# Attention operand stacks regrouped so that the max-score and score matmuls contract over all 128 partitions, with a larger shared SBUF area

A Trainium2 kernel in raw Bass, reviewed for correctness before it was run.

## The reference

~~~python
import numpy as np
import jax
import jax.numpy as jnp
def _softmax(x, axis=-1):
    return jax.nn.softmax(x, axis=axis)
def _gelu(x):
    return jax.nn.gelu(x, approximate=True)
def _silu(x):
    return jax.nn.silu(x)
def _sigmoid(x):
    return jax.nn.sigmoid(x)
def _layernorm(x, axis=-1, eps=1e-05):
    m = jnp.mean(x, axis=axis, keepdims=True)
    v = jnp.var(x, axis=axis, keepdims=True)
    return (x - m) / jnp.sqrt(v + eps)
def _scatter_add(tgt, idx, src, axis=0):
    return tgt.at[idx].add(src)
def _segment_sum(src, seg, n):
    return jax.ops.segment_sum(src, seg, n)
kernel_name = 'mk_hybrid_d1_jaxref_r8_ef69be'
def setup_inputs(seed: int=0):
    np.random.seed(seed)
    _w = jnp.asarray
    def _L0_attn_a_setup():
        import jax, jax.numpy as jnp
        import numpy as np
        NUM_HEADS = 32
        HIDDEN = 256
        HEAD_DIM = HIDDEN // NUM_HEADS
        BATCH = 2
        SEQ = 256
        STD = 0.02
        def _split_heads(x):
            b, s, _ = x.shape
            return x.reshape(b, s, NUM_HEADS, HEAD_DIM).transpose(0, 2, 1, 3)
        key = jax.random.key(seed)
        ks = jax.random.split(key, 9)
        def w(k):
            return jax.random.normal(k, (HIDDEN, HIDDEN), dtype=jnp.float32) * STD
        return {'hidden_states': jax.random.normal(ks[0], (BATCH, SEQ, HIDDEN), dtype=jnp.float32), 'Wq': w(ks[1]), 'bq': jnp.zeros((HIDDEN,), jnp.float32), 'Wk': w(ks[2]), 'bk': jnp.zeros((HIDDEN,), jnp.float32), 'Wv': w(ks[3]), 'bv': jnp.zeros((HIDDEN,), jnp.float32), 'Wo': w(ks[4]), 'bo': jnp.zeros((HIDDEN,), jnp.float32)}
    _L0_attn_a_in = _L0_attn_a_setup()
    def _L0_attn_b_setup():
        import jax, jax.numpy as jnp
        import numpy as np
        B, L, D = (2, 256, 256)
        H, HK = (32, 8)
        HD = D // H
        W = 128
        key = jax.random.key(seed)
        ks = jax.random.split(key, 5)
        s = 1.0 / np.sqrt(D).astype(np.float32)
        return {'x': jax.random.normal(ks[0], (B, L, D), jnp.float32), 'wq': jax.random.normal(ks[1], (D, D), jnp.float32) * s, 'wk': jax.random.normal(ks[2], (D, HK * HD), jnp.float32) * s, 'wv': jax.random.normal(ks[3], (D, HK * HD), jnp.float32) * s, 'wo': jax.random.normal(ks[4], (D, D), jnp.float32) * s}
    _L0_attn_b_in = _L0_attn_b_setup()
    def _L0_ffn_setup():
        import jax, jax.numpy as jnp
        import numpy as np
        def _sparsify_2to4(h):
            B, S, I = h.shape
            g = h.reshape(B, S, I // 4, 4)
            a = jnp.abs(g)
            _, idx = jax.lax.top_k(a, 2)
            pos = jnp.arange(4)
            mask = (pos == idx[..., 0:1]) | (pos == idx[..., 1:2])
            return (g * mask.astype(g.dtype)).reshape(B, S, I)
        key = jax.random.key(seed)
        k1, k2, k3, k4 = jax.random.split(key, 4)
        B, S, H, I = (4, 256, 256, 1024)
        x = jax.random.normal(k1, (B, S, H), dtype=jnp.float32)
        w_gate = jax.random.normal(k2, (H, I), dtype=jnp.float32) / np.sqrt(H)
        w_up = jax.random.normal(k3, (H, I), dtype=jnp.float32) / np.sqrt(H)
        w_down = jax.random.normal(k4, (I, H), dtype=jnp.float32) / np.sqrt(I)
        return {'x': x, 'w_gate': w_gate, 'w_up': w_up, 'w_down': w_down}
    _L0_ffn_in = _L0_ffn_setup()
    _d = {'L0_attn_a_hidden_states': _L0_attn_a_in['hidden_states'], 'L0_attn_a_Wq': _L0_attn_a_in['Wq'], 'L0_attn_a_bq': _L0_attn_a_in['bq'], 'L0_attn_a_Wk': _L0_attn_a_in['Wk'], 'L0_attn_a_bk': _L0_attn_a_in['bk'], 'L0_attn_a_Wv': _L0_attn_a_in['Wv'], 'L0_attn_a_bv': _L0_attn_a_in['bv'], 'L0_attn_a_Wo': _L0_attn_a_in['Wo'], 'L0_attn_a_bo': _L0_attn_a_in['bo'], 'L0_attn_b_wq': _L0_attn_b_in['wq'], 'L0_attn_b_wk': _L0_attn_b_in['wk'], 'L0_attn_b_wv': _L0_attn_b_in['wv'], 'L0_attn_b_wo': _L0_attn_b_in['wo'], 'L0_ffn_w_gate': _L0_ffn_in['w_gate'], 'L0_ffn_w_up': _L0_ffn_in['w_up'], 'L0_ffn_w_down': _L0_ffn_in['w_down']}
    _x0 = _d['L0_attn_a_hidden_states']
    _d['L0_attn_a_hidden_states'] = jax.random.normal(jax.random.fold_in(jax.random.key(seed), 1), (2, 1024, 256), dtype=_x0.dtype)
    del _x0
    return _d
def reference(L0_attn_a_hidden_states, L0_attn_a_Wq, L0_attn_a_bq, L0_attn_a_Wk, L0_attn_a_bk, L0_attn_a_Wv, L0_attn_a_bv, L0_attn_a_Wo, L0_attn_a_bo, L0_attn_b_wq, L0_attn_b_wk, L0_attn_b_wv, L0_attn_b_wo, L0_ffn_w_gate, L0_ffn_w_up, L0_ffn_w_down):
    def _L0_attn_a_ref(hidden_states, Wq, bq, Wk, bk, Wv, bv, Wo, bo):
        import jax, jax.numpy as jnp
        import numpy as np
        NUM_HEADS = 32
        HIDDEN = 256
        HEAD_DIM = HIDDEN // NUM_HEADS
        BATCH = 2
        SEQ = 256
        STD = 0.02
        def _split_heads(x):
            b, s, _ = x.shape
            return x.reshape(b, s, NUM_HEADS, HEAD_DIM).transpose(0, 2, 1, 3)
        scale = 1.0 / jnp.sqrt(jnp.float32(HEAD_DIM))
        q = _split_heads(hidden_states @ Wq + bq)
        k = _split_heads(hidden_states @ Wk + bk)
        v = _split_heads(hidden_states @ Wv + bv)
        scores = jnp.einsum('bhqd,bhkd->bhqk', q, k) * scale
        probs = jax.nn.softmax(scores, axis=-1)
        ctx = jnp.einsum('bhqk,bhkd->bhqd', probs, v)
        b, h, s, d = ctx.shape
        ctx = ctx.transpose(0, 2, 1, 3).reshape(b, s, h * d)
        return ctx @ Wo + bo
    def _L0_attn_b_ref(x, wq, wk, wv, wo):
        import jax, jax.numpy as jnp
        import numpy as np
        B, L, D = (2, 256, 256)
        H, HK = (32, 8)
        HD = D // H
        W = 128
        Bb, Ll, Dm = x.shape
        n_rep = H // HK
        q = (x @ wq).reshape(Bb, Ll, H, HD).transpose(0, 2, 1, 3)
        k = jnp.repeat((x @ wk).reshape(Bb, Ll, HK, HD), n_rep, axis=2).transpose(0, 2, 1, 3)
        v = jnp.repeat((x @ wv).reshape(Bb, Ll, HK, HD), n_rep, axis=2).transpose(0, 2, 1, 3)
        scores = jnp.einsum('bhqd,bhkd->bhqk', q, k) / jnp.float32(np.sqrt(HD))
        i = jnp.arange(Ll)[:, None]
        j = jnp.arange(Ll)[None, :]
        amask = jnp.where((j >= i - W) & (j < i), jnp.float32(-10000000000.0), jnp.float32(0.0))
        attn = jax.nn.softmax(scores + amask[None, None, :, :], axis=-1)
        out = jnp.einsum('bhqk,bhkd->bqhd', attn, v).reshape(Bb, Ll, Dm)
        return out @ wo
    def _L0_ffn_ref(x, w_gate, w_up, w_down):
        import jax, jax.numpy as jnp
        import numpy as np
        def _sparsify_2to4(h):
            B, S, I = h.shape
            g = h.reshape(B, S, I // 4, 4)
            a = jnp.abs(g)
            _, idx = jax.lax.top_k(a, 2)
            pos = jnp.arange(4)
            mask = (pos == idx[..., 0:1]) | (pos == idx[..., 1:2])
            return (g * mask.astype(g.dtype)).reshape(B, S, I)
        h = jax.nn.silu(jnp.einsum('bsh,hi->bsi', x, w_gate)) * jnp.einsum('bsh,hi->bsi', x, w_up)
        h_sparse = _sparsify_2to4(h)
        return jnp.einsum('bsi,ih->bsh', h_sparse, w_down)
    x = L0_attn_a_hidden_states
    x = x + _L0_attn_a_ref(_layernorm(x, axis=-1), L0_attn_a_Wq, L0_attn_a_bq, L0_attn_a_Wk, L0_attn_a_bk, L0_attn_a_Wv, L0_attn_a_bv, L0_attn_a_Wo, L0_attn_a_bo)
    x = x + _L0_ffn_ref(_layernorm(x, axis=-1), L0_ffn_w_gate, L0_ffn_w_up, L0_ffn_w_down)
    x = x + _L0_attn_b_ref(_layernorm(x, axis=-1), L0_attn_b_wq, L0_attn_b_wk, L0_attn_b_wv, L0_attn_b_wo)
    x = x + _L0_ffn_ref(_layernorm(x, axis=-1), L0_ffn_w_gate, L0_ffn_w_up, L0_ffn_w_down)
    return x
_drawn_inputs = setup_inputs
def setup_inputs(seed=0):
    import zlib
    import numpy as np
    out = dict(_drawn_inputs(seed))
    spreads = {'L0_attn_a_bq': (0.0, 0.8),
     'L0_attn_a_bk': (0.0, 0.8),
     'L0_attn_a_bv': (0.0, 0.1),
     'L0_attn_a_bo': (0.0, 0.1)}
    factors = {'L0_attn_a_Wq': 8.0, 'L0_attn_a_Wk': 7.761, 'L0_attn_a_Wv': 4.059}
    for name, (base, spread) in spreads.items():
        noise = np.random.default_rng([zlib.crc32(name.encode()), seed]).standard_normal(out[name].shape)
        drawn = base * np.exp(spread * noise) if base else spread * noise
        out[name] = jnp.asarray(drawn.astype(out[name].dtype))
    for name, factor in factors.items():
        out[name] = (out[name] * factor).astype(out[name].dtype)
    return out
~~~

## The kernel before

This version passed the check below.

Parts that the change does not touch are left out, as marked.

~~~python
from contextlib import ExitStack
import concourse.bass as bass
from concourse import mybir
F32 = mybir.dt.float32
BF16 = mybir.dt.bfloat16
ALU = mybir.AluOpType
ACT = mybir.ActivationFunctionType
AX = mybir.AxisListType
P = 128
BATCH, SEQ, D = 2, 1024, 256
TOKENS = BATCH * SEQ
TILES = TOKENS // P
BT = SEQ // P
DK = D // P
HEADS, HD = 32, 8
KV_HEADS = 8
WINDOW = 128
MASK = -10000000000.0
SCALE = 1.0 / float(HD) ** 0.5
EPS = 1e-5
INNER = 1024
BANK = 512
HALF = SEQ // BANK
GH = 4
GPB = HEADS // GH
GROUPS = BATCH * GPB
PARTS = 3
Q_PART = (0, 0, 1, 1, 0, 2)
K_PART = (0, 1, 0, 1, 2, 0)
ROWS = HD * len(Q_PART)
MROW = ROWS + 8
KEYROWS = MROW + PARTS
PAR = 64
UNITS = HALF * BT
CHUNKS = GH * BT
CPH = CHUNKS // HALF
PRING = 4
VW = 32
def masked_blocks(unit):
    qh, kt = divmod(unit, BT)
    return [(kind, kt + kind - qh * (BANK // P)) for kind in (0, 1)
            if kt + kind < BT and (kt + kind) // (BANK // P) == qh]
MASKED_UNITS = [u for u in range(UNITS) if masked_blocks(u)]
MPG = len(MASKED_UNITS)
def hybrid_kernel(nc, x_in, wq_a, bq_a, wk_a, bk_a, wv_a, bv_a, wo_a, bo_a,
                  wq_b, wk_b, wv_b, wo_b, w_gate, w_up, w_down, out):
    ctx = ExitStack()
    with ctx:
        def sb(name, shape, dt=F32):
            return ctx.enter_context(nc.sbuf_tensor(name, shape, dt))
        def sem(name):
            return ctx.enter_context(nc.semaphore(name))
        def dram(name, shape, dt):
            return nc.dram_tensor(name, shape, dt, kind="Internal").ap()
        q_stacks = dram("q_stacks", (GROUPS, GH, ROWS, SEQ), BF16)
        k_stacks = dram("k_stacks", (GROUPS, GH, ROWS, SEQ), BF16)
        k_stacks_b = dram("k_stacks_b", (GROUPS, ROWS, SEQ), BF16)
        q_stacks_b = dram("q_stacks_b", (GROUPS, GH, ROWS, SEQ), BF16)
        max_rows = dram("max_rows", (2, HALF, 2, PARTS, GH // 2 * BANK), BF16)
        ctx_rows = [dram(f"ctx_rows{a}", (GROUPS, GH, VW, SEQ), F32) for a in range(2)]
        inv_rows = [dram(f"inv_rows{a}", (BATCH, HEADS, SEQ), F32) for a in range(2)]
        x = sb("x", [P, TILES, D])
        xn = sb("xn", [P, BT, D])
        xnT = sb("xnT", [P, DK, TOKENS])
        stats = sb("stats", [P, BT, 6])
        mv = sb("mv", [P, BT, 2])
        std = sb("std", [P, BT])
        rstd = sb("rstd", [P, BT])
        eps = sb("eps", [P, 1])
        ident = sb("ident", [P, P])
        ident_bf = sb("ident_bf", [P, P], BF16)
        wqkvo = [sb(f"wqkvo{i}", [P, DK, D]) for i in range(4)]
        wqo_b = [sb(f"wqo_b{i}", [P, DK, D]) for i in range(2)]
        wkv_b = [sb(f"wkv_b{i}", [P, DK, KV_HEADS * HD]) for i in range(2)]
        wg = sb("wg", [P, DK, INNER])
        wu = sb("wu", [P, DK, INNER])
        wd = sb("wd", [P, INNER // P, D])
        bqk = sb("bqk", [P, 2, DK])
        bv_rows = sb("bv_rows", [P, D])
        bo_rows = sb("bo_rows", [P, D])
        band = sb("band", [P, 2, 2 * P])
        band_out = sb("band_out", [P, 2, 2 * P])
        vsb = sb("vsb", [P, GROUPS, BT, GH * HD])
        mneg = sb("mneg", [P, HALF, CPH])
        mband = sb("mband", [P, HALF, CPH])
        mrest = sb("mrest", [P, HALF, CPH])
        mres1 = sb("mres1", [P, HALF, CPH])
        mres2 = sb("mres2", [P, HALF, CPH])
        nought = sb("nought", [P, HALF, CPH])
        mparts = sb("mparts", [P, HALF, 2, PARTS, CPH // 2], BF16)
        mT = sb("mT", [CPH * PARTS, HALF, P], BF16)
        sums = sb("sums", [P, BATCH, 2 * P])
        isums = sb("isums", [P, BATCH, 2 * P])
        area = sb("area", [P, 20480])
        top = [0]
        def carve(n_bytes, shape, dt):
            size = 4 if dt == F32 else 2
            n = 1
            for s in shape:
                n *= s
            a = top[0]
            top[0] += n * size // 4
            v = area[:, a:top[0]]
            if dt != F32:
                v = v.bitcast(dt)
            names = "abcd"[:len(shape)]
            return v.rearrange("p (" + " ".join(names) + ") -> p " + " ".join(names),
                               **{names[i]: shape[i] for i in range(len(shape))})
        stack_max = carve(0, [2, 2, 2, SEQ], BF16)
        stack = carve(0, [2, 2, 2, SEQ], BF16)
        vaug = carve(0, [2, BT, GH, VW], F32)
        probs = carve(0, [PRING, GH, BANK], F32)
        ctx_sb = carve(0, [HALF, BANK], F32)
        parts = ctx_top = None
        attention_top = top[0]
        top[0] = attention_top - HALF * BANK - PRING * GH * BANK
        parts = carve(0, [2, PARTS, SEQ], BF16)
        resid = carve(0, [2, BANK], F32)
        top[0] = attention_top - HALF * BANK - PRING * GH * BANK
        ctxn = carve(0, [2, DK, BANK], F32)
        inv = carve(0, [2, DK, BANK], F32)
        top[0] = 0
        hid = carve(0, [2, INNER // P, BANK], F32)
        gated = carve(0, [2, BANK], F32)
        mag = carve(0, [4, BANK], F32)
        wins = carve(0, [6, BANK], BF16)
        tally = carve(0, [4, BANK], BF16)
        tally2 = carve(0, [4, BANK], BF16)
        assert top[0] <= 20480 and attention_top <= 20480, (top[0], attention_top)
        psum = ctx.enter_context(nc.psum_tensor("psum", [P, 8, BANK], F32))
        T_BANK = psum[:, 7, :].bitcast(BF16)
        PV_BANK = 6
        x_loaded = [sem(f"x_loaded{b}") for b in range(BATCH)]
        w_loaded = [sem("wa_loaded"), sem("wb_loaded")]
        wf_loaded = sem("wf_loaded")
        bias_loaded = sem("bias_loaded")
        stacks_stored = sem("stacks_stored")
        max_loaded = [sem(f"max_stack_loaded{i}") for i in range(2)]
        st_loaded = [sem(f"stack_loaded{i}") for i in range(2)]
        mrow_stored = sem("mrow_stored")
        mrow_loaded = sem("mrow_loaded")
        ctx_stored = sem("ctx_stored")
        sums_loaded = sem("sums_loaded")
        inv_stored = sem("inv_stored")
        ctx_loaded = [sem(f"ctx_loaded{i}") for i in range(2)]
        out_stored = sem("out_stored")
        const_ready = sem("const_ready")
        area_set = sem("area_set")
        ln_stats, ln_mv, ln_sd, ln_rstd, ln_xn = (sem(s) for s in ("ln_stats", "ln_mv", "ln_sd", "ln_rstd", "ln_xn"))
        ln_tr, ln_evac = sem("ln_tr"), sem("ln_evac")
        proj_ready, hi_done, rest_done, mid_done, lo_done = (
            sem(s) for s in ("proj_ready", "hi_done", "rest_done", "mid_done", "lo_done"))
        v_ready, v_done = sem("v_ready"), sem("v_done")
        vaug_ready = sem("vaug_ready")
        max_ready, max_used = sem("max_ready"), sem("max_used")
        cols_ready, split_done, mparts_ready = sem("cols_ready"), sem("split_done"), sem("mparts_ready")
        mT_ready, mT_copied = sem("mT_ready"), sem("mT_copied")
# ... lines 158 to 165 left out
        QUARTERS = [
# ... lines 167 to 169 left out
        PCH = [2 * len(q) for q in QUARTERS]
        PBASE = [0, BATCH * PCH[0]]
        VCH = [BT // 2, 1]
        VBASE = [0, BATCH * VCH[0]]
        SD = 16 * len(Q_PART)
        NQ = [len(q) for q in QUARTERS]
        QBASE = [0, BATCH * NQ[0]]
        w_a = [[wqkvo[0], wqkvo[1], wqkvo[2], wqkvo[3]], [wqo_b[0], wkv_b[0], wkv_b[1], wqo_b[1]]]
        STACK_DMAS = 64
# ... lines 179 to 182 left out
        def _(sp):
            for b in range(BATCH):
                sp.dma_start(x[:, b * BT:(b + 1) * BT, :],
                             x_in[b].rearrange("(t p) d -> p t d", p=P)).then_inc(x_loaded[b], 16)
            for w, src in zip(wqkvo, (wq_a, wk_a, wv_a, wo_a)):
                sp.dma_start(w[:], src.rearrange("(k p) n -> p k n", p=P)).then_inc(w_loaded[0], 16)
            for i, src in enumerate((bq_a, bk_a)):
                sp.dma_start(bqk[:, i, :], src.rearrange("(m p) -> p m", p=P),
                             allow_slow_non_contiguous=True).then_inc(bias_loaded, 16)
            for dst, src in ((bv_rows, bv_a), (bo_rows, bo_a)):
                sp.dma_start(dst[:], src.rearrange("(o d) -> o d", o=1).to_broadcast((P, D))).then_inc(bias_loaded, 16)
            for w, src in zip((*wqo_b, *wkv_b), (wq_b, wo_b, wk_b, wv_b)):
                sp.dma_start(w[:], src.rearrange("(k p) n -> p k n", p=P)).then_inc(w_loaded[1], 16)
            for w, src in ((wg, w_gate), (wu, w_up)):
                sp.dma_start(w[:], src.rearrange("(k p) n -> p k n", p=P)).then_inc(wf_loaded, 16)
            sp.dma_start(wd[:].rearrange("p (h r) n -> p h r n", h=2),
                         w_down.rearrange("(h p r) n -> p h r n", h=2, r=4)).then_inc(wf_loaded, 16)
            def store_stacks(a, b):
                for j, (w, m, rows) in enumerate(QUARTERS[a]):
                    n = QBASE[a] + b * NQ[a] + j
                    sp.wait_ge(lo_done, PBASE[a] + b * PCH[a] + 2 * j + 2)
                    for blk, part in enumerate((Q_PART, K_PART)[w]):
                        if a == 1 and w == 1:
                            dst = k_stacks_b[b * GPB:(b + 1) * GPB, blk * HD:(blk + 1) * HD, :]
                        else:
                            stacks = ((q_stacks, k_stacks), (q_stacks_b, None))[a][w]
                            g0 = b * GPB + m * (P // HD // GH)
                            dst = stacks[g0:g0 + P // HD // GH, :, blk * HD:(blk + 1) * HD, :]
                        sp.dma_start(dst, parts[0:rows, n % 2, part, :]).then_inc(stacks_stored, 16)
            def load_stack(a, g, buf, dst, done):
                for par in range(2):
                    lo = PAR * par
                    qs = (q_stacks, q_stacks_b)[a]
                    sp.dma_start(dst[lo:lo + ROWS, buf, 0, :, :],
                                 qs[g, par::2].rearrange("a r t -> r a t")).then_inc(done, 16)
                    if a == 0:
                        sp.dma_start(dst[lo:lo + ROWS, buf, 1, :, :],
                                     k_stacks[g, par::2].rearrange("a r t -> r a t")).then_inc(done, 16)
                    else:
                        sp.dma_start(dst[lo:lo + ROWS, buf, 1, 0, :], k_stacks_b[g]).then_inc(done, 16)
            def load_max_stack(a, g, buf):
                if not isinstance(g, int) or g >= 2 or a:
                    sp.wait_ge(max_ready, CHUNKS * (GROUPS * a + g - 1))
                load_stack(a, g, buf, stack_max, max_loaded[buf])
            def load_st_stack(a, g, buf):
                if not isinstance(g, int) or g >= 2 or a:
                    sp.wait_ge(st_ready, GH * UNITS * (GROUPS * a + g - 1))
                load_stack(a, g, buf, stack, st_loaded[buf])
            def move_max(a, g, buf, qh):
                n = HALF * (GROUPS * a + g) + qh
                sp.wait_ge(mT_copied, n + 1)
                if not isinstance(g, int) or n >= 4:
                    sp.wait_ge(mrow_loaded, 32 * (n - 3))
                sp.dma_start(max_rows[buf, qh].rearrange("a c (i t) -> (a c i) t", t=P),
                             mT[:, qh, :]).then_inc(mrow_stored, 16)
                sp.wait_ge(mrow_stored, 16 * (n + 1))
                for par in range(2):
                    lo = PAR * par + MROW
                    sp.dma_start(stack[lo:lo + PARTS, buf, 0, :, qh * BANK:(qh + 1) * BANK],
                                 max_rows[buf, qh, par].rearrange("c (i t) -> c i t", i=GH // 2)
                                 ).then_inc(mrow_loaded, 16)
            def store_ctx(a, g, qh):
                sp.wait_ge(ctx_copied, HALF * (GROUPS * a + g) + qh + 1)
                sp.dma_start(ctx_rows[a][g, :, :, qh * BANK:(qh + 1) * BANK], ctx_sb[:, qh, :]).then_inc(ctx_stored, 16)
            def group(a, g, buf, first=False, ahead=2):
                if ahead >= 2:
                    load_max_stack(a, g + 2, buf)
                if ahead >= 1:
                    load_st_stack(a, g + 1, 1 - buf)
                if not first:
                    store_ctx(a, g - 1, 1)
                move_max(a, g, buf, 1)
                store_ctx(a, g, 0)
                if ahead >= 1:
                    move_max(a, g + 1, 1 - buf, 0)
            for a in range(2):
                store_stacks(a, 0)
                sp.wait_ge(stacks_stored, SD * (QBASE[a] + NQ[a]))
                sp.wait_ge(area_set, 5 + a)
                load_max_stack(a, 0, 0)
                load_st_stack(a, 0, 0)
                load_max_stack(a, 1, 1)
                store_stacks(a, 1)
                sp.wait_ge(stacks_stored, SD * (QBASE[a] + BATCH * NQ[a]))
                move_max(a, 0, 0, 0)
                group(a, 0, 0, first=True)
                with sp.Fori(0, (GROUPS - 4) // 2) as i:
# ... lines 270 to 307 left out
        def _(pe):
# ... lines 309 to 319 left out
            def project(a, b):
                pe.wait_ge(w_loaded[a], 64)
                pe.wait_ge(ln_evac, 4 * (4 * a + b) + 4)
                for j, (w, m, rows) in enumerate(QUARTERS[a]):
                    for half in range(HALF):
                        n = PBASE[a] + b * PCH[a] + 2 * j + half
                        if n >= 4:
                            pe.wait_ge(rest_done, n - 3)
                        for k in range(DK):
                            mm = pe.matmul(psum[0:rows, n % 4, :], w_a[a][w][:, k, m * P:m * P + rows],
                                           xnT[:, k, b * SEQ + half * BANK:b * SEQ + (half + 1) * BANK],
                                           start=(k == 0), stop=(k == DK - 1))
                        mm.then_inc(proj_ready, 1)
                width = (D, KV_HEADS * HD)[a]
                per = BANK // width
                for v in range(VCH[a]):
                    n = VBASE[a] + b * VCH[a] + v
                    if n >= 2:
                        pe.wait_ge(v_done, n - 1)
                    for t in range(per):
                        tok = b * SEQ + (v * per + t) * P
                        for k in range(DK):
                            mm = pe.matmul(psum[:, 4 + n % 2, t * width:(t + 1) * width], xnT[:, k, tok:tok + P],
                                           w_a[a][2][:, k, :], start=(k == 0), stop=(k == DK - 1))
                    mm.then_inc(v_ready, 1)
            def max_scores(a, g, buf, c):
                qh, r = divmod(c, CPH)
                head, qt = divmod(r, BT // HALF)
                tile, n = qh * (BT // HALF) + qt, CHUNKS * (GROUPS * a + g) + c
                lo = PAR * (head % 2)
                if c == 0:
                    pe.wait_ge(max_loaded[buf], loads(GROUPS * a + g, buf))
                if not isinstance(g, int) or n >= 2:
                    pe.wait_ge(max_used, n - 1)
                q = stack_max[lo:lo + MROW, buf, 0, head // 2, tile * P:(tile + 1) * P]
                keys = stack_max[lo:lo + MROW, buf, 1, 0 if a else head // 2, :]
                slot = psum[:, 2 + 2 * (c % 2):4 + 2 * (c % 2), :].rearrange("p b c -> p (b c)")
                if a == 0:
                    pieces = [(0, 0, BANK), (BANK, BANK, BANK)]
                else:
                    pieces, at = [], 0
                    while at < SEQ:
                        key = ((tile - 1) * P + at) % SEQ
                        size = min(BANK - at % BANK, SEQ - key)
                        pieces.append((at, key, size))
                        at += size
                for at, key, size in pieces:
                    mm = pe.matmul(slot[:, at:at + size], q, keys[:, key:key + size], start=True, stop=True,
                                   skip_group_check=True)
                mm.then_inc(max_ready, 1)
            def turn_max(a, g, qh):
                n = HALF * (GROUPS * a + g) + qh
                pe.wait_ge(mparts_ready, n + 1)
                if not isinstance(g, int) or n >= 1:
                    pe.wait_ge(mT_copied, n)
                pe.sem_inc(turn_started, 1)
                pe.transpose(T_BANK[0:CPH * PARTS, 0:P], mparts[:, qh].rearrange("p a c i -> p (a c i)"),
                             ident_bf[:]).then_inc(mT_ready, 1)
            def scores(a, g, buf, u, head):
                qh, kt = divmod(u, BT)
                n = GH * (UNITS * (GROUPS * a + g) + u) + head
                lo = PAR * (head % 2)
                if head == 0 and u == 0:
                    pe.wait_ge(st_loaded[buf], loads(GROUPS * a + g, buf))
                if head == 0 and kt == 0:
                    pe.wait_ge(mrow_loaded, 32 * (HALF * (GROUPS * a + g) + qh + 1))
                if not isinstance(g, int) or n >= 2:
                    pe.wait_ge(exp_done, n - 1)
                pe.matmul(psum[:, head % 2, :],
                          stack[lo:lo + KEYROWS, buf, 1, 0 if a else head // 2, kt * P:(kt + 1) * P],
                          stack[lo:lo + KEYROWS, buf, 0, head // 2, qh * BANK:(qh + 1) * BANK],
                          start=True, stop=True).then_inc(st_ready, 1)
            def times_v(a, g, buf, u):
                qh, kt = divmod(u, BT)
                if a == 1 and u in MASKED_UNITS:
                    pe.wait_ge(masked, MPG * g + MASKED_UNITS.index(u) + 1)
                else:
                    pe.wait_ge(exp_done, GH * (UNITS * (GROUPS * a + g) + u + 1))
                if u == 0:
                    pe.wait_ge(vaug_ready, GROUPS * a + g + 1)
                if kt == 0 and (not isinstance(g, int) or HALF * (GROUPS * a + g) + qh > 0):
                    pe.wait_ge(ctx_copied, HALF * (GROUPS * a + g) + qh)
                for head in range(GH):
                    mm = pe.matmul(psum[head * VW:(head + 1) * VW, PV_BANK, :], vaug[:, buf, kt, head, :],
                                   probs[:, u % PRING, head, :], start=(kt == 0), stop=(kt == BT - 1))
                mm.then_inc(pv_done, 1)
            def group(a, g, buf, first=False, ahead=True):
                for u in range(UNITS):
                    if u == 3:
                        turn_max(a, g, 1)
                    if u == 11 and ahead:
                        turn_max(a, g + 1, 0)
                    scores(a, g, buf, u, 0)
                    scores(a, g, buf, u, 1)
                    if ahead:
                        max_scores(a, g + 1, 1 - buf, 2 * u)
                    scores(a, g, buf, u, 2)
                    if ahead:
                        max_scores(a, g + 1, 1 - buf, 2 * u + 1)
# ... lines 419 to 436 left out
            def gate_up(f, c, h):
                for r in range(4):
                    n = 32 * f + 8 * c + 4 * h + r
                    cols = slice(h * 4 * P + r, (h + 1) * 4 * P, 4)
                    for w, base, done in ((wg, 0, gate_ready), (wu, 2, up_ready)):
                        if n >= 2:
                            pe.wait_ge(hid_done, n - 1)
                        for k in range(DK):
                            mm = pe.matmul(psum[:, base + r % 2, :], w[:, k, cols],
                                           xnT[:, k, c * BANK:(c + 1) * BANK], start=(k == 0), stop=(k == DK - 1))
                        mm.then_inc(done, 1)
            def down(f, c):
                pe.wait_ge(sparse_done, 8 * f + 2 * c + 2)
# ... lines 450 to 490 left out
        def _(act):
# ... lines 492 to 504 left out
            def split(a):
                total = BATCH * PCH[a]
                for i in range(total + 1):
                    if i < total:
# ... lines 509 to 511 left out
                        n, s = PBASE[a] + i, QBASE[a] + b * NQ[a] + j
                        if s >= 2 and half == 0:
                            act.wait_ge(stacks_stored, SD * (s - 1))
                        act.wait_ge(proj_ready, n + 1)
                        dst = parts[0:rows, s % 2, 0, half * BANK:(half + 1) * BANK]
                        if a == 0:
                            act.activation(dst, psum[0:rows, n % 4, :], ACT.Identity,
                                           bias=bqk[:, w, m:m + 1]).then_inc(hi_done, 1)
                        else:
                            act.copy(dst, psum[0:rows, n % 4, :]).then_inc(hi_done, 1)
                    if i:
                        b, r = divmod(i - 1, PCH[a])
# ... lines 524 to 529 left out
            def exps(a, g, u):
                G = GROUPS * a + g
                if not isinstance(g, int) or UNITS * G + u >= PRING:
                    act.wait_ge(pv_done, UNITS * G + u - PRING + 1)
                for head in range(GH):
                    act.wait_ge(st_ready, GH * (UNITS * G + u) + head + 1)
                    act.activation(probs[:, u % PRING, head, :], psum[:, head % 2, :], ACT.Exp,
                                   scale=SCALE).then_inc(exp_done, 1)
            def copy_ctx(a, g, qh):
# ... lines 539 to 543 left out
            def group(a, g, first=False):
                for u in range(UNITS):
                    exps(a, g, u)
                    if u == 0 and not first:
                        copy_ctx(a, g - 1, 1)
                    if u == BT:
                        copy_ctx(a, g, 0)
            def feed_forward(f):
                for c in range(TOKENS // BANK):
                    for h in range(2):
                        for r in range(5):
# ... lines 555 to 560 left out
                            if r:
                                act.wait_ge(hid_done, n)
                                if r == 1 and 8 * f + 2 * c + h:
                                    act.wait_ge(wins_done, 3 * (8 * f + 2 * c + h))
                                act.activation(mag[:, r - 1, :], hid[:, c % 2, 4 * h + r - 1, :],
# ... lines 566 to 583 left out
        def _(dve):
            def norm(k, b):
                n = 2 * k + b
                if k == 0:
                    dve.wait_ge(x_loaded[b], 16)
                else:
                    dve.wait_ge(x_updated, 8 * (k - 1) + 4 * (b + 1))
                if n:
# ... lines 592 to 602 left out
                for t in range(BT):
                    if n and t % 2 == 0:
                        dve.wait_ge(ln_tr, 4 * (n - 1) + t // 2 + 1)
                    dve.tensor_scalar(xn[:, t, :], x[:, b * BT + t, :], mv[:, t, 0:1], rstd[:, t:t + 1],
                                      ALU.subtract, ALU.mult).then_inc(ln_xn, 1)
            def copy_v(a, b):
                for v in range(VCH[a]):
# ... lines 610 to 612 left out
                    if a == 0:
                        dve.tensor_tensor(
                            vsb[:, b * GPB:(b + 1) * GPB, 2 * v:2 * v + 2, :].rearrange("p g k c -> p k g c"),
                            bank.rearrange("p (k g c) -> p k g c", k=2, g=GPB),
                            bv_rows[:].rearrange("p (o g c) -> p o g c", o=1, g=GPB).to_broadcast((P, 2, GPB, GH * HD)),
                            ALU.add).then_inc(v_done, 1)
                    else:
                        dve.tensor_copy(
                            vsb[:, b * GPB:(b + 1) * GPB, :, 0:HD].rearrange("p g k c -> p k g c"),
                            bank.rearrange("p (k g c) -> p k g c", k=BT, g=GPB)).then_inc(v_done, 1)
            def split(a):
                total = BATCH * PCH[a]
                for i in range(total + 1):
                    if i and i % PCH[a] == 0:
                        copy_v(a, i // PCH[a] - 1)
                    if i < total:
# ... lines 629 to 636 left out
                        if a == 0:
                            dve.scalar_tensor_tensor(out=resid[0:rows, n % 2, :], in0=psum[0:rows, n % 4, :],
                                                     scalar=bqk[:, w, m:m + 1], in1=hi, op0=ALU.add,
                                                     op1=ALU.subtract).then_inc(rest_done, 1)
                        else:
                            dve.tensor_tensor(resid[0:rows, n % 2, :], psum[0:rows, n % 4, :], hi,
                                              ALU.subtract).then_inc(rest_done, 1)
# ... lines 644 to 653 left out
            def maxima(a, g, c):
                qh, r = divmod(c, CPH)
                head, qt = divmod(r, BT // HALF)
                G = GROUPS * a + g
                col = (head % 2) * (CPH // 2) + (head // 2) * (BT // HALF) + qt
                if r == 0 and (not isinstance(g, int) or G >= 1):
                    dve.wait_ge(mparts_ready, HALF * (G - 1) + qh + 1)
                dve.wait_ge(max_ready, CHUNKS * G + c + 1)
                slot = psum[:, 2 + 2 * (c % 2):4 + 2 * (c % 2), :].rearrange("p b c -> p (b c)")
                if a == 0:
                    dve.tensor_reduce(mneg[:, qh, col:col + 1], slot, AX.X, ALU.max, negate=True).then_inc(max_used, 1)
                else:
                    if not isinstance(g, int) or c >= 2 or g:
                        dve.wait_ge(max_used, CHUNKS * G + c - 1)
                    later = 1 if qh * (BT // HALF) + qt else 0
                    dve.tensor_reduce(mrest[:, qh, col:col + 1], slot[:, 2 * P:SEQ], AX.X, ALU.max, negate=True)
                    dve.tensor_tensor_reduce(band_out[:, c % 2, :], slot[:, 0:2 * P], band[:, later, :], 1.0, -3.0e38,
                                             ALU.add, ALU.max, mband[:, qh, col:col + 1]).then_inc(max_used, 1)
# ... lines 672 to 675 left out
            def copy_turned(a, g, qh):
                n = HALF * (GROUPS * a + g) + qh
                dve.wait_ge(mT_ready, n + 1)
                if not isinstance(g, int) or n >= 2:
                    dve.wait_ge(mrow_stored, 16 * (n - 1))
                dve.tensor_copy(mT[:, qh, :], T_BANK[0:CPH * PARTS, 0:P]).then_inc(mT_copied, 1)
            def group(a, g, ahead=True):
                for u in range(UNITS):
# ... lines 684 to 686 left out
                    if u == 3:
                        copy_turned(a, g, 1)
                    if u == 11 and ahead:
                        copy_turned(a, g + 1, 0)
            def project_out(a):
# ... lines 692 to 704 left out
            def feed_forward(f):
                for c in range(TOKENS // BANK):
                    for h in range(2):
                        n0 = 8 * f + 2 * c + h
                        if c >= 2 and h == 0:
                            dve.wait_ge(down_ready, 8 * f + 2 * (c - 1))
                        for r in range(4):
# ... lines 712 to 714 left out
                            dve.tensor_tensor(hid[:, c % 2, 4 * h + r, :], psum[:, 2 + r % 2, :], gated[:, r % 2, :],
                                              ALU.mult).then_inc(hid_done, 1)
                        if h == 0 and c:
                            add_down(f, c - 1)
                        dve.wait_ge(mag_done, 4 * (n0 + 1))
                        if n0:
                            dve.wait_ge(tally2_done, 4 * n0)
                        for lo, w0, w1 in ((0, 0, 3), (1, 3, 5), (2, 5, 6)):
                            k = w1 - w0
                            dve.tensor_tensor(wins[:, w0:w1, :], mag[:, lo:lo + 1, :].to_broadcast((P, k, BANK)),
                                              mag[:, lo + 1:4, :], ALU.is_ge).then_inc(wins_done, 1)
                        dve.wait_ge(wins_done, 3 * (n0 + 1))
                        if n0:
# ... lines 728 to 747 left out
            for a in range(2):
                for b in range(BATCH):
                    norm(2 * a, b)
                split(a)
                for c in range(CHUNKS):
                    maxima(a, 0, c)
                    if c == CPH + 7:
                        copy_turned(a, 0, 0)
                group(a, 0)
                with dve.Fori(0, (GROUPS - 2) // 2) as i:
                    group(a, 2 * i + 1)
                    group(a, 2 * i + 2)
                group(a, GROUPS - 1, ahead=False)
                project_out(a)
                for b in range(BATCH):
                    norm(2 * a + 1, b)
                feed_forward(a)
        @block.gpsimd
        def _(pool):
            pool.memset(ident[:], 0.0).then_inc(area_set, 1)
            pool.wait_ge(area_set, 1)
            pool.affine_select(out=ident[:], in_=ident[:], compare_op=ALU.not_equal, fill=1.0, base=0,
                               pattern=[[-1, P]], channel_multiplier=1).then_inc(split_done, 1)
            pool.wait_ge(split_done, 1)
            pool.tensor_copy(ident_bf[:], ident[:])
            pool.memset(nought[:], 0.0)
            pool.memset(eps[:], EPS).then_inc(const_ready, 1)
            def set_area():
                pool.memset(stack_max[:, :, 0], 0.0)
                pool.memset(stack_max[:, :, 1], 1.0)
                pool.memset(stack[:, :, 0], 0.0)
                pool.memset(stack[:, :, 1], 1.0)
                pool.memset(vaug[:].rearrange("p a b c d -> p (a b c d)"), 1.0).then_inc(area_set, 1)
            def extend_v(a, g, buf):
                G = GROUPS * a + g
                if not isinstance(g, int) or g >= 2:
                    pool.wait_ge(pv_done, UNITS * (G - 1))
                if isinstance(g, int) and g == 0:
                    pool.wait_ge(v_done, VBASE[a] + BATCH * VCH[a])
                pool.wait_ge(area_set, 5 + a)
                src = vsb[:, g, :, 0:(GH * HD, HD)[a]]
                if a == 0:
                    src = src.rearrange("p k (h d) -> p k h d", d=HD)
                else:
                    src = src.rearrange("p k (h d) -> p k h d", h=1).to_broadcast((P, BT, GH, HD))
                pool.tensor_copy(vaug[:, buf, :, :, 0:HD], src).then_inc(vaug_ready, 1)
            def split_max(a, g, qh):
                G = GROUPS * a + g
                n = HALF * G + qh
                if a == 0:
                    pool.wait_ge(max_used, CHUNKS * G + CPH * (qh + 1))
                else:
                    pool.wait_ge(cols_ready, HALF * g + qh + 1)
                if not isinstance(g, int) or n >= 2:
                    pool.wait_ge(mT_ready, n - 1)
                def view(t):
                    return t[:, qh, :].rearrange("p (a i) -> p a i", a=2)
                s0 = 1 + 4 * n
                pool.tensor_tensor(mparts[:, qh, :, 0, :], view(mneg), view(nought), ALU.add).then_inc(split_done, 1)
                pool.wait_ge(split_done, s0 + 1)
# ... lines 808 to 814 left out
            def mask_probs(a, g, u):
                pool.wait_ge(exp_done, GH * (UNITS * (GROUPS * a + g) + u + 1))
                pool.sem_inc(mask_started, 1)
                for kind, tile in masked_blocks(u):
                    v = probs[:, u % PRING, :, tile * P:(tile + 1) * P]
                    if kind == 0:
                        ins = pool.affine_select(out=v, in_=v, compare_op=ALU.is_ge, fill=0.0, base=0,
                                                 pattern=[[0, GH], [-1, P]], channel_multiplier=1)
                    else:
                        ins = pool.affine_select(out=v, in_=v, compare_op=ALU.is_gt, fill=0.0, base=0,
                                                 pattern=[[0, GH], [1, P]], channel_multiplier=-1)
                ins.then_inc(masked, 1)
            def group(a, g, buf, ahead=True):
                for u in range(UNITS):
                    if a == 1 and u in MASKED_UNITS:
                        mask_probs(a, g, u)
                    if u == 1:
                        split_max(a, g, 1)
                    if u == 4 and ahead:
                        extend_v(a, g + 1, 1 - buf)
                    if u == 9 and ahead:
                        split_max(a, g + 1, 0)
            pool.memset(band[:], MASK).then_inc(area_set, 1)
# ... lines 838 to 862 left out
_INS = ["L0_attn_a_hidden_states", "L0_attn_a_Wq", "L0_attn_a_bq", "L0_attn_a_Wk", "L0_attn_a_bk", "L0_attn_a_Wv",
        "L0_attn_a_bv", "L0_attn_a_Wo", "L0_attn_a_bo", "L0_attn_b_wq", "L0_attn_b_wk", "L0_attn_b_wv",
        "L0_attn_b_wo", "L0_ffn_w_gate", "L0_ffn_w_up", "L0_ffn_w_down"]
_OUTS = [((2, 1024, 256), "float32")]
def kernel(**inputs):
# ... lines 868 to 873 left out
    for name in _INS:
        a = _np.ascontiguousarray(inputs[name])
        arrays[f"in_{name}_dram"] = a
        args.append(nc.dram_tensor(f"in_{name}_dram", a.shape, _mybir.dt.from_np(a.dtype), kind="ExternalInput").ap())
    for i, (shape, dtype) in enumerate(_OUTS):
        dt = _mybir.dt.from_np(_np.dtype(dtype))
        args.append(nc.dram_tensor(f"out_{i}_dram", shape, dt, kind="ExternalOutput").ap())
# ... lines 881 to 884 left out
~~~

## The change

The query stacks get one slot per head, `q_max` and `q_st`, in which only the partitions of that head's parity carry data and the rest stay zero. The key stacks, `k_max` and `k_st`, keep two heads of a pair one above the other. Both score matmuls can then read whole 128-partition operands instead of slices that start at partition 0 or 64, because the zeros in the query cancel the other head's keys. The shared area grows to 24576 words to hold the wider query stacks.

~~~diff
--- before.py
+++ after.py
@@ -28,9 +28,8 @@
 Q_PART = (0, 0, 1, 1, 0, 2)
 K_PART = (0, 1, 0, 1, 2, 0)
 ROWS = HD * len(Q_PART)
 MROW = ROWS + 8
-KEYROWS = MROW + PARTS
 PAR = 64
 UNITS = HALF * BT
 CHUNKS = GH * BT
 CPH = CHUNKS // HALF
@@ -90,9 +89,9 @@
         mparts = sb("mparts", [P, HALF, 2, PARTS, CPH // 2], BF16)
         mT = sb("mT", [CPH * PARTS, HALF, P], BF16)
         sums = sb("sums", [P, BATCH, 2 * P])
         isums = sb("isums", [P, BATCH, 2 * P])
-        area = sb("area", [P, 20480])
+        area = sb("area", [P, 24576])
         top = [0]
         def carve(n_bytes, shape, dt):
             size = 4 if dt == F32 else 2
             n = 1
@@ -105,10 +104,10 @@
                 v = v.bitcast(dt)
             names = "abcd"[:len(shape)]
             return v.rearrange("p (" + " ".join(names) + ") -> p " + " ".join(names),
                                **{names[i]: shape[i] for i in range(len(shape))})
-        stack_max = carve(0, [2, 2, 2, SEQ], BF16)
-        stack = carve(0, [2, 2, 2, SEQ], BF16)
+        q_max, q_st = (carve(0, [2, GH, SEQ], BF16) for _ in range(2))
+        k_max, k_st = (carve(0, [2, GH // 2, SEQ], BF16) for _ in range(2))
         vaug = carve(0, [2, BT, GH, VW], F32)
         probs = carve(0, [PRING, GH, BANK], F32)
         ctx_sb = carve(0, [HALF, BANK], F32)
         parts = ctx_top = None
@@ -125,9 +124,9 @@
         mag = carve(0, [4, BANK], F32)
         wins = carve(0, [6, BANK], BF16)
         tally = carve(0, [4, BANK], BF16)
         tally2 = carve(0, [4, BANK], BF16)
-        assert top[0] <= 20480 and attention_top <= 20480, (top[0], attention_top)
+        assert top[0] <= 24576 and attention_top <= 24576, (top[0], attention_top)
         psum = ctx.enter_context(nc.psum_tensor("psum", [P, 8, BANK], F32))
         T_BANK = psum[:, 7, :].bitcast(BF16)
         PV_BANK = 6
         x_loaded = [sem(f"x_loaded{b}") for b in range(BATCH)]
@@ -208,27 +207,27 @@
                             stacks = ((q_stacks, k_stacks), (q_stacks_b, None))[a][w]
                             g0 = b * GPB + m * (P // HD // GH)
                             dst = stacks[g0:g0 + P // HD // GH, :, blk * HD:(blk + 1) * HD, :]
                         sp.dma_start(dst, parts[0:rows, n % 2, part, :]).then_inc(stacks_stored, 16)
-            def load_stack(a, g, buf, dst, done):
+            def load_stack(a, g, buf, q, keys, done):
                 for par in range(2):
                     lo = PAR * par
                     qs = (q_stacks, q_stacks_b)[a]
-                    sp.dma_start(dst[lo:lo + ROWS, buf, 0, :, :],
+                    sp.dma_start(q[lo:lo + ROWS, buf, par::2, :],
                                  qs[g, par::2].rearrange("a r t -> r a t")).then_inc(done, 16)
                     if a == 0:
-                        sp.dma_start(dst[lo:lo + ROWS, buf, 1, :, :],
+                        sp.dma_start(keys[lo:lo + ROWS, buf, :, :],
                                      k_stacks[g, par::2].rearrange("a r t -> r a t")).then_inc(done, 16)
                     else:
-                        sp.dma_start(dst[lo:lo + ROWS, buf, 1, 0, :], k_stacks_b[g]).then_inc(done, 16)
+                        sp.dma_start(keys[lo:lo + ROWS, buf, 0, :], k_stacks_b[g]).then_inc(done, 16)
             def load_max_stack(a, g, buf):
                 if not isinstance(g, int) or g >= 2 or a:
                     sp.wait_ge(max_ready, CHUNKS * (GROUPS * a + g - 1))
-                load_stack(a, g, buf, stack_max, max_loaded[buf])
+                load_stack(a, g, buf, q_max, k_max, max_loaded[buf])
             def load_st_stack(a, g, buf):
                 if not isinstance(g, int) or g >= 2 or a:
                     sp.wait_ge(st_ready, GH * UNITS * (GROUPS * a + g - 1))
-                load_stack(a, g, buf, stack, st_loaded[buf])
+                load_stack(a, g, buf, q_st, k_st, st_loaded[buf])
             def move_max(a, g, buf, qh):
                 n = HALF * (GROUPS * a + g) + qh
                 sp.wait_ge(mT_copied, n + 1)
                 if not isinstance(g, int) or n >= 4:
@@ -237,9 +236,9 @@
                              mT[:, qh, :]).then_inc(mrow_stored, 16)
                 sp.wait_ge(mrow_stored, 16 * (n + 1))
                 for par in range(2):
                     lo = PAR * par + MROW
-                    sp.dma_start(stack[lo:lo + PARTS, buf, 0, :, qh * BANK:(qh + 1) * BANK],
+                    sp.dma_start(q_st[lo:lo + PARTS, buf, par::2, qh * BANK:(qh + 1) * BANK],
                                  max_rows[buf, qh, par].rearrange("c (i t) -> c i t", i=GH // 2)
                                  ).then_inc(mrow_loaded, 16)
             def store_ctx(a, g, qh):
                 sp.wait_ge(ctx_copied, HALF * (GROUPS * a + g) + qh + 1)
@@ -345,15 +344,14 @@
             def max_scores(a, g, buf, c):
                 qh, r = divmod(c, CPH)
                 head, qt = divmod(r, BT // HALF)
                 tile, n = qh * (BT // HALF) + qt, CHUNKS * (GROUPS * a + g) + c
-                lo = PAR * (head % 2)
                 if c == 0:
                     pe.wait_ge(max_loaded[buf], loads(GROUPS * a + g, buf))
                 if not isinstance(g, int) or n >= 2:
                     pe.wait_ge(max_used, n - 1)
-                q = stack_max[lo:lo + MROW, buf, 0, head // 2, tile * P:(tile + 1) * P]
-                keys = stack_max[lo:lo + MROW, buf, 1, 0 if a else head // 2, :]
+                q = q_max[:, buf, head, tile * P:(tile + 1) * P]
+                keys = k_max[:, buf, 0 if a else head // 2, :]
                 slot = psum[:, 2 + 2 * (c % 2):4 + 2 * (c % 2), :].rearrange("p b c -> p (b c)")
                 if a == 0:
                     pieces = [(0, 0, BANK), (BANK, BANK, BANK)]
                 else:
@@ -377,18 +375,17 @@
                              ident_bf[:]).then_inc(mT_ready, 1)
             def scores(a, g, buf, u, head):
                 qh, kt = divmod(u, BT)
                 n = GH * (UNITS * (GROUPS * a + g) + u) + head
-                lo = PAR * (head % 2)
                 if head == 0 and u == 0:
                     pe.wait_ge(st_loaded[buf], loads(GROUPS * a + g, buf))
                 if head == 0 and kt == 0:
                     pe.wait_ge(mrow_loaded, 32 * (HALF * (GROUPS * a + g) + qh + 1))
                 if not isinstance(g, int) or n >= 2:
                     pe.wait_ge(exp_done, n - 1)
                 pe.matmul(psum[:, head % 2, :],
-                          stack[lo:lo + KEYROWS, buf, 1, 0 if a else head // 2, kt * P:(kt + 1) * P],
-                          stack[lo:lo + KEYROWS, buf, 0, head // 2, qh * BANK:(qh + 1) * BANK],
+                          k_st[:, buf, 0 if a else head // 2, kt * P:(kt + 1) * P],
+                          q_st[:, buf, head, qh * BANK:(qh + 1) * BANK],
                           start=True, stop=True).then_inc(st_ready, 1)
             def times_v(a, g, buf, u):
                 qh, kt = divmod(u, BT)
                 if a == 1 and u in MASKED_UNITS:
@@ -772,12 +769,10 @@
             pool.tensor_copy(ident_bf[:], ident[:])
             pool.memset(nought[:], 0.0)
             pool.memset(eps[:], EPS).then_inc(const_ready, 1)
             def set_area():
-                pool.memset(stack_max[:, :, 0], 0.0)
-                pool.memset(stack_max[:, :, 1], 1.0)
-                pool.memset(stack[:, :, 0], 0.0)
-                pool.memset(stack[:, :, 1], 1.0)
+                for t, value in ((q_max, 0.0), (q_st, 0.0), (k_max, 1.0), (k_st, 1.0)):
+                    pool.memset(t, value)
                 pool.memset(vaug[:].rearrange("p a b c d -> p (a b c d)"), 1.0).then_inc(area_set, 1)
             def extend_v(a, g, buf):
                 G = GROUPS * a + g
                 if not isinstance(g, int) or g >= 2:
~~~

## The check

The check is the build for the chip, then a run in the instruction-level simulator with its race detector on. The run must end, and the outputs must be finite and agree with the reference within bounds. The ways it can end:

A. it passes
B. a data race: two accesses to the same memory (SBUF, PSUM or DRAM) that nothing orders, a PSUM bank conflict among them
C. a semaphore race: a wait that different increments can meet, or an increment or clear that is not ordered with a wait and can change what the wait sees
D. deadlock or hang: instructions wait on each other for ever, whether the build finds the cycle, the simulator stops, or the run times out
E. NaN or inf turns up in an output or on the way
F. wrong values: finite, but they differ from the reference by more than the check allows
G. a read of memory that was never written or still holds another tile's data, or an access out of bounds
H. the build refuses the kernel: no space, an operand or instruction that the hardware rules do not allow, or a check of the builder such as low-precision accumulation
I. the chip stops the program with an error

## The review, before the run

**Contraction (highest risk).** A head's product now sums over all 128 rows.
- `q[lo:lo + ROWS, buf, par::2, :]` fills rows 0–47 of heads 0 and 2, and rows 64–111 of heads 1 and 3. All other query rows stay at the memset 0.0.
- Key rows of the other parity are finite loaded data, and key rows 48–63 and 112–127 are 1.0. Each multiplies a zero, apart from the ones under the max rows below.
- For the second attention both parities load `k_stacks_b[g]` into slot 0. That is the slot read by `0 if a else head // 2`.

**Max rows.** `q_st[lo:lo + PARTS, buf, par::2, ...]` writes rows 56–58 of even heads and 120–122 of odd heads.
- The opposite rows of each slot stay zero, so the key's ones add only the head's own three parts.
- The source order is `c i t` with i = head // 2, which matches slot par + 2i. Shapes are [3, 2, 512] on both sides.
- `q_max` never receives these rows.

**Zeros surviving.** No DMA writes a slot's off-parity rows. The feed-forward does overwrite the area, but `set_area` runs again for the second attention, and SP waits `area_set, 5 + a` before loading. Only the last memset increments, as before, so the count is unchanged.

**Layout in words.**
- `q_max` 0–4096, `q_st` 4096–8192, `k_max` 8192–10240, `k_st` 10240–12288.
- `vaug` 12288–14336, `probs` 14336–22528, `ctx_sb` to 23552, below 24576.
- `parts` and `ctxn` start at 23552 − 1024 − 8192 = 14336, still exactly the start of `probs`. Their overlap with `probs` is the same as before.
- The memsets end at 14336, so they do not touch `parts`.

**New aliases with the feed-forward.** `hid` to `tally2` still occupy 0–14848. `wins`, `tally` and most of `tally2` now lie over `k_st` and `vaug`, and the end of `tally2` lies over `ctxn`.
- Forward direction: DVE finishes both `norm(2 * a + 1, b)` calls, which wait on `x_updated`, before it writes `hid`. The output projection's reads of `ctxn` are therefore finished, and the later feed-forward steps follow from `hid_done` and `wins_done`.
- `gated` now covers `k_max` instead of `vaug`. Both are PE-read, and the same in-order PE stream orders them.
- Back direction: the second `set_area` already had to follow the last `down` read of `hid`. That read follows `sparse_done`, which follows every use of `wins` and the tallies.
- Pool's exact wait is in left-out lines, so this alias deserves the least trust.

**Buffer reuse.**
- `load_st_stack` for group g' waits for 64·(g' − 1) `st_ready` increments within the first attention (16·16 more groups' worth of heads and units being offset by `GROUPS * a`). That covers group g' − 2, the last user of that buffer.
- `load_max_stack` does the same with `max_ready`.
- PE now reads both parities, but it already waited for all four loads and for both 16-increments of `mrow_loaded` (32 per half).
- `move_max` of half 1 writes columns 512–1023 while half 0 reads columns 0–511. The bytes are disjoint, and the old strided write interleaved with reads in the same way.

**Space.** Outside the area the visible tensors come to about 108,050 bytes per partition: `x` and `xnT` 16 KiB each, `vsb` 16 KiB, the feed-forward weights 24 KiB, and the rest smaller. The area adds 98,304, giving about 206,360 bytes. The Trainium skill's SBUF page gives about 208 KiB usable. It fits with roughly 6.5 KB spare, and would not fit a 192 KiB limit.

**Build rules.** Stationary operands are [128, 128] and moving operands at most [128, 512]. DMA patterns keep three dimensions with a contiguous last one. The memsets take plain 4-D views. No visible use of `stack`, `stack_max` or `KEYROWS` remains.

**Numerics and PSUM.** Added products are exact zeros. Banks, flags and waits are untouched.

Least trusted: the second `set_area` over the tallies, then the SBUF total.

A 0.88, B 0.04, C 0.01, D 0.01, E 0.01, F 0.02, G 0.01, H 0.02, I 0.00

Forecast: A

## The result

The version passed the check.

## Why

The run shows only that the version passed. The reasons below come from the printed code, and every slip named here is not run.

**The wider contraction.** `MROW` is 56, so the old operands took 56 or 59 rows of one parity. The new ones take all 128.
- A query slot carries data only in its own parity, through `sp.dma_start(q[lo:lo + ROWS, buf, par::2, :],`. Heads 0 and 2 fill rows 0–47; heads 1 and 3 fill rows 64–111.
- The max parts go to rows 56–58 or 120–122 through `q_st[lo:lo + PARTS, buf, par::2, qh * BANK:(qh + 1) * BANK]`.
- Every other row keeps the 0.0 of `set_area`, so the other head's keys and the rest of the key padding of 1.0 are multiplied by zero. Those factors are finite, so each extra product is exactly zero.

Several slips would break this. Without the memset of `q_st`, off-parity rows would be unwritten in the first attention, and the score matmuls would read memory that was never written. If the second attention read key slot `head // 2`, heads 2 and 3 would meet the constant 1.0, because only slot 0 is loaded there. Dropping one of the two `k_stacks_b[g]` loads as a duplicate, with the wait counts lowered to match, would leave the 1.0 of the fill under the heads of that parity.

**The zeros in the second attention.** `hid` takes words 0–8192, exactly the range of `q_max` and `q_st`, so the first feed-forward destroys the zeros. The fill therefore has to be repeated before the loads. The second call of `set_area` is in left-out lines; SP's `sp.wait_ge(area_set, 5 + a)`, which asks for one increment more in the second attention, fits it. Keeping that increment but skipping the fill would leave halves of fp32 feed-forward words in the off-parity query rows, read as BF16 and multiplied by the keys.

**Layout.** The two query stacks end at 8192, the keys at 12288, `vaug` at 14336, `probs` at 22528 and `ctx_sb` at 23552.
- `parts` and `ctxn` start at 23552 − 1024 − 8192 = 14336, where `probs` starts and the memsets end.
- With the area and its assert left at 20480, the build would have stopped at the latest at the assert on `attention_top`.
- The visible tensors come to about 206,360 bytes per partition. The Trainium skill's SBUF page gives about 208 KiB usable.

**Feed-forward over attention buffers.** `gated` and `mag` now lie over `k_max` and `k_st`; `wins` over `k_st` and `vaug`; `tally` over `vaug`; `tally2` half over `vaug` and half over `probs` and `ctxn`.
- ACT waits on `hid_done` before it writes `mag`, and DVE waits on `mag_done` before `wins`. `hid` is computed from the gate and up matmuls. Those come after the attention matmuls if PE's order, partly left out, follows the reference.
- The overlap with `ctxn` and `inv` shrank. Before, `mag`, `wins`, `tally` and `tally2` covered words of both. Now only the last 512 words of `tally2` reach `ctxn`.

**Reuse and counts.** Semaphores and thresholds are unchanged.
- Apart from the first two groups of the first attention, `load_st_stack` waits for `GH * UNITS * (GROUPS * a + g - 1)`, 64 per group, so all heads of the buffer's last group are done.
- Each head now reads both parities of its keys. The waits on the loads already stood only at the first head of a group and so had to cover both parities before.
- `move_max` of half 1 writes columns 512–1023 while half 0 reads columns 0–511.

**Not settled.** Pool's wait before the second `set_area`, the definition of `loads` and parts of the tally code are left out. The pass fits correct ordering there but does not show which line provides it. No error margin or time is shown.

## On a chip

A simulator pass leaves open how the change affects time: heads of opposite parity used to lie in different row groups, and the Trainium skill's page "TensorE: Matmul & The Clock Gate" says matmuls in distinct row groups can run at once, which full 128-row operands cannot. Results on silicon are also open, since no run on a chip is shown.

## The review in hindsight

The review was right, and the contraction paragraph decided it: "All other query rows stay at the memset 0.0", joined to the check that every key row is loaded or 1.0. The paragraph on the zeros surviving the feed-forward addressed a way this could fail in the second attention alone.

Some details are wrong or thin.
- The parenthesis "(16·16 more groups' worth of heads and units being offset by `GROUPS * a`)" does not match the code. `GROUPS` is 16, so the second attention adds 64·16 = 1024 to the `st_ready` threshold. The conclusion about reuse still holds.
- "most of `tally2`" should be half: words 13824–14336 lie over `vaug` and 14336–14848 over `ctxn`.
- `mag` is missing from the list of aliases, although it lies over `k_max` and `k_st`.
- The overlap of the feed-forward with `ctxn` is listed under new aliases, but the earlier layout had more of it.

Naming the second `set_area` as the place of least trust was fair, because Pool's wait there is left out.

## What to carry to other kernels

When operands are widened to all 128 partitions by zero padding, check for every slot that one factor of each extra product is zero and the other has been written and is finite. Check it again in each later pass if another phase reuses the memory and destroys the zeros. When buffers in a shared area grow, recompute every offset in words, including buffers placed relative to the top, and list which phase's tensors now overlap. Add up the whole SBUF use against the usable size.
